# A change to a kernel

A Trainium2 kernel in raw Bass. Each change is traced through the code before it is run; then its result is given, and at the end why.

## The inputs

From the reference program:

~~~python
kernel_name = 'mk_gps_d1_gnn_r8_0aa927'
~~~

The reference program's inputs, by name, type and shape:

~~~text
x: float32 [6250, 256]
src: int32 [200000]
dst: int32 [200000]
L0_gnn_W: float32 [256, 256]
L0_gnn_attn_fc: float32 [4, 128]
L0_gnn_ln_gamma: float32 [256]
L0_gnn_ln_beta: float32 [256]
L0_gnn_ffn_w: float32 [256, 256]
L0_gnn_ffn_b: float32 [256]
L0_mix_Wqkv: float32 [768, 256]
L0_mix_bqkv: float32 [768]
L0_mix_Wproj: float32 [256, 256]
L0_mix_bproj: float32 [256]
L0_mix_temperature: float32 [1, 8, 1, 1]
L0_ffn_gamma: float32 [256]
L0_ffn_beta: float32 [256]
L0_ffn_Wr: float32 [256, 8]
L0_ffn_br: float32 [8]
L0_ffn_W1: float32 [8, 256, 512]
L0_ffn_b1: float32 [8, 512]
L0_ffn_W2: float32 [8, 512, 256]
L0_ffn_b2: float32 [8, 256]
~~~

## The kernel

This version passes the check below. Parts that the changes do not touch are left out, as marked.

~~~python
import math
from contextlib import ExitStack
import numpy as np
import concourse.bass as bass
from concourse import mybir
F32 = mybir.dt.float32
I32 = mybir.dt.int32
BF16 = mybir.dt.bfloat16
ALU = mybir.AluOpType
ACT = mybir.ActivationFunctionType
AX = mybir.AxisListType
P = 128
N = 6250
C = 256
# ... lines 15 to 17 left out
LAST = N - (NT - 1) * P
GH, GD = 4, 64
TW = C + GH
# ... lines 21 to 29 left out
XE, HID = 8, 512
GT = 7
# ... lines 32 to 44 left out
GE = U * P
NGR = -(-E // GE)
STEPS = -(-(NGR + NT - 1) // 4) * 4
LAPS = STEPS // 4
AGT = STEPS - NGR + 1
PLAN = 512
# ... lines 51 to 61 stand in the diff
LN_EPS = 1e-5
SCALE = float(MD) ** 0.25
WIDTH1 = C + 2 * GH
S1_LOADS = 8 + 2 * GH
S4_LOADS = 9
NORMS = 2 * MH + 1
ROOT = math.sqrt(C)
# ... lines 69 to 85 left out
    def __init__(self, engine, sem, idle=None):
        self.engine, self.sem, self.idle, self.count = engine, sem, idle, 0
    def mark(self, instruction):
        instruction.then_inc(self.sem, 1)
        self.count = self.count + 1
# ... lines 91 to 94 left out
    def then(self, instruction, alone=True):
        self.mark(instruction)
        self.settle(alone)
# ... lines 98 to 103 left out
def _build(nc, t, ctx):
    def sb(name, shape, dt=F32):
        return ctx.enter_context(nc.sbuf_tensor(name, shape, dt))
    def sem(name):
        return ctx.enter_context(nc.semaphore(name))
    def over(ap, pattern, offset=0):
        return bass.AP(ap.tensor, ap.offset + offset, [list(ap.ap[0])] + [list(x) for x in pattern])
    table = nc.dram_tensor("table", [NP, TW], F32).ap()
    q_dram = nc.dram_tensor("q_dram", [NP, MH * XD], F32).ap()
    kv_dram = nc.dram_tensor("kv_dram", [NP, PAIRS, KVW], F32).ap()
# ... lines 114 to 120 stand in the diff
    agg = sb("agg", [P, AGT, TW])
    sd_tab = sb("sd_tab", [P, NT, 2 * GH])
    row_tab = sb("row_tab", [P, NT, 2 * GH])
    planes = sb("planes", [P, AGT * 4 * GH])
    row_pl = planes[:, :].bitcast(BF16).rearrange("p (a b n) -> p a b n", a=AGT, b=4)
# ... lines 126 to 131 left out
    away = sb("away", [P, 2, GE], BF16)
# ... lines 133 to 150 left out
    used = [0]
    def carve(*shape, at=None):
        size = int(np.prod(shape))
        start = used[0] if at is None else at
        if at is None:
            used[0] += size
        assert start + size <= ROOM, (start, size)
        v = room[:, start:start + size]
        if len(shape) == 2:
            v = v.rearrange("p (a b) -> p a b", a=shape[0])
        elif len(shape) == 3:
            v = v.rearrange("p (a b c) -> p a b c", a=shape[0], b=shape[1])
        elif len(shape) == 4:
            v = v.rearrange("p (a b c d) -> p a b c d", a=shape[0], b=shape[1], c=shape[2])
        return v
# ... lines 166 to 190 left out
    assert used[0] <= PLAN_AT, used[0]
    used[0] = PLAN_AT
# ... lines 193 to 199 left out
    stage1_end = used[0]
    words = plan[0:1, 0, :].bitcast(I32)
    used[0] = 0
# ... lines 203 to 220 left out
    stage3_end = used[0]
    used[0] = 0
# ... lines 223 to 236 left out
    few = carve(8, XE)
    sums = carve(2, BMAX)
    jacc = carve(2, max(BTILES))
    zidx = carve(len(BATCHES), XE)
    seg_end = carve(XE)
    seg_at = carve(XE)
    jrow = carve(max(BTILES))
# ... lines 244 to 247 left out
    places = carve(2, NT)
    tile_e = carve(TILES)
    tile_r = carve(TILES)
# ... lines 251 to 262 stand in the diff
    stage4_end = used[0]
    assert stage3_end <= stage4_end
    steps_a = col_step[:, :, :].rearrange("p a u -> p (a u)").bitcast(F32)
# ... lines 266 to 269 left out
    b2 = spare[:, :].rearrange("p (e n) -> p e n", e=XE)
    w2 = carve(XE, 4, C)
# ... lines 272 to 281 left out
    zeros = zero_t
    pbank = [ctx.enter_context(nc.psum_tensor(f"bank{i}", [P, 512], F32)) for i in range(8)]
# ... lines 284 to 386 left out
    mask_ready = sem("mask_ready")
    rank_made = sem("rank_made")
    routed = sem("routed")
# ... lines 390 to 398 stand in the diff
    h_done = sem("h_done")
    ye_made = sem("ye_made")
    ye_done = sem("ye_done")
# ... lines 402 to 404 left out
    out_done = [sem(f"out_done{i}") for i in range(4)]
    kv_parts = sem("kv_parts")
    KL = -(-NT // 4)
# ... lines 408 to 424 stand in the diff
        for i in range(GT * (last - first)):
            due_rows[BOFF[b] + BTILES[b] + 2 + i].append(GT * first + i)
    batch_of = [b for b, n in enumerate(BTILES) for _ in range(n)]
    tiles_of = [b for b, (first, last) in enumerate(BATCHES) for _ in range(GT * (last - first))]
    def turn(g, ph):
        return 2 * g + ph if g >= BATCHES[0][1] else BATCHES[0][1] * ph + g
    def ff_bank(g, j):
        return pbank[2 if j % 2 == 0 else 3 if g < BATCHES[0][1] else 0]
    def own(g, pair):
        return pair[g if g < BATCHES[0][1] else 0]
# ... lines 435 to 439 left out
    def _(sp):
# ... lines 441 to 443 left out
        def store_tile(a):
            rows = bass.ds(a.n * P, P)
            sp.wait_ge(proj_copied, a.n + 1)
            sp.dma_start(table[rows, :], whs[:, a.slot, :]).then_inc(st_out[a.slot], 16)
            sp.wait_ge(qkn_done, a.n + 1)
            sp.dma_start(q_dram[rows, :], qs[:, a.slot, :]).then_inc(st_out[a.slot], 16)
            sp.dma_start(kv_dram[rows, :, :], kvs[:, a.slot, :, :]).then_inc(st_out[a.slot], 16)
# ... lines 451 to 460 left out
        def load_row(k):
            if k.after(4):
                sp.wait_ge(rows_taken, k.n - 3)
            sp.dma_start(rows_b[:, k.slot, :], rows_dram[bass.ds(k.n, 1), :].rearrange("a n -> (a n)").partition_broadcast(P)).then_inc(row_in[k.slot], 16)
# ... lines 465 to 473 left out
        def load_k(pair, j, s):
# ... lines 475 to 479 left out
            sp.dma_start(unit_in[:, s, :], kv_dram[bass.ds((4 * j + s) * P, P), pair, :]).then_inc(unit_loaded[s], 16)
        def load_q(q, s):
# ... lines 482 to 485 left out
            sp.dma_start(unit_in[:, s, 0:2 * XD], q_dram[bass.ds(q * P, P), s * 2 * XD:(s + 1) * 2 * XD]).then_inc(unit_loaded[s], 16)
        def store_mix(q):
            sp.wait_ge(mix_copied, q + 1)
            sp.dma_start(mix_dram[bass.ds(q * P, P), :], mixo[:, :]).then_inc(mix_stored, 16)
# ... lines 490 to 494 left out
        early += [(w2[:, e, :, :], t["W2"][e].rearrange("(c p) n -> p c n", p=P), s_w4e) for e in range(XE)]
# ... lines 496 to 527 left out
        def load_table(g):
            if g >= BATCHES[0][1]:
                sp.wait_ge(x1_ready, g)
            sp.dma_start(own(g, g_c)[:, :, :], table[g * TOK:(g + 1) * TOK, 0:C].rearrange("(a p) n -> p a n", p=P)).then_inc(table_loaded[g % 2], 16)
        def load_residual(g):
            full = (GT - 1) * P
            if g >= BATCHES[0][1]:
# ... lines 535 to 546 left out
        def prepare(g, part):
            if part == 1:
                load_residual(g)
            if part == 2:
                load_mix(g)
            if part == 3:
# ... lines 553 to 571 stand in the diff
                sp.wait_ge(out_done[s], 16 * (i // 4))
            if i == 0 or tiles_of[i] != tiles_of[i - 1]:
                sp.wait_ge(x1_stored, 16 * BATCHES[tiles_of[i]][1])
            sp.dma_start(x1_t[:, s, :], x1_dram[i * P:(i + 1) * P, :]).then_inc(x1_in[s], 16)
        def store_rows(i):
            rows = P if i < NT - 1 else LAST
            sp.wait_ge(comb_done, i + 1)
            sp.dma_start(t["out"][i * P:i * P + rows, :], x1_t[0:rows, i % 4, :]).then_inc(out_done[i % 4], 16)
# ... lines 580 to 587 left out
        for e in range(XE // 2, XE):
            sp.dma_start(w1[:, e, :], t["W1x"][e]).then_inc(w1_in, 16)
        store_x1(0)
# ... lines 591 to 601 stand in the diff
                load_first(BOFF.index(n + 3))
            for i in due_rows[n - 3] if n >= 3 else ():
                store_rows(i)
# ... lines 605 to 609 left out
    def _(pool):
        o = Order(pool, pord_s, idle)
        o.mark(pool.memset(ident[:], 0.0))
        o.settle()
        o.mark(pool.affine_select(out=ident[:], in_=ident[:], compare_op=ALU.not_equal, fill=1.0, base=0,
# ... lines 615 to 688 left out
        pool.partition_all_reduce(dmax[:], mxs[:], P, bass.bass_isa.ReduceOp.max).then_inc(s_dmax_all, 1)
        pool.wait_ge(s_sorted_out, 16)
        pool.wait_ge(s_pidx, 1)
        for b in range(4):
            pool.indirect_dma_start(plan[:, b, :].bitcast(I32), None, sorted_dram,
                                    bass.IndirectOffsetOnAxis(ap=pidx[:, b:b + 1], axis=0)).then_inc(s_pgather, 16)
# ... lines 695 to 697 left out
        def take_index(k):
            if k.after(4):
                alone(pool, gathered[k.slot], 16 * U * k.lap)
            pool.tensor_copy(ixbuf[:, k.slot, :].bitcast(I32), col_step[:, bass.ds(k.n, 1), :].rearrange("p a u -> p (a u)")).then_inc(idx_ready, 1)
        def gather(k):
            if k.after(4):
                free = pool.value_load(first_step[0:1, bass.ds(k.n - 3, 1)], min_val=1, max_val=STEPS)
# ... lines 705 to 709 left out
            for u in range(U):
                pool.indirect_dma_start(G[:, k.slot, u, :], None, table,
                                        bass.IndirectOffsetOnAxis(ap=ixbuf[:, k.slot, u:u + 1].bitcast(I32), axis=0)
# ... lines 713 to 730 left out
        pool.partition_all_reduce(mxs[:], dmax[:], P, bass.bass_isa.ReduceOp.max).then_inc(s_mall, 1)
        pool.memset(dsp[:, 16:32], -0.5).then_inc(s_mall, 1)
        pool.iota(jrow[0:1, :], pattern=[[1, max(BTILES)]], base=0, channel_multiplier=0,
# ... lines 734 to 748 left out
        def prepare(g, part):
            if part == 0:
                powers(g, 0)
            if part == 2:
                pool.wait_ge(mix_loaded[g % 2], 16 * (g // 2 + 1))
                mix = own(g, g_c)
                pool.tensor_tensor(mix[:, :, :], mix[:, :, :], b_proj[:, :].unsqueeze(1).to_broadcast([P, GT, C]), ALU.add).then_inc(mix_biased, 1)
            if part == 3:
                powers(g, 1)
            if part == 8:
                b = tiles_of[g * GT]
                pool.wait_ge(routed, g + 1)
                for i in range(GT * g, GT * (g + 1)):
# ... lines 762 to 777 stand in the diff
                pool.wait_ge(comb_done, i - 3)
            for k in range(2):
                pool.indirect_dma_start(yg[:, s, k, :], None, y_dram[b],
# ... lines 781 to 793 stand in the diff
    def _(act):
        o = Order(act, aord_s)
        act.wait_ge(s_prep, 1)
        act.activation(w_h[:, :, C:WIDTH1], pbank[0][:, 0:4 * GH].rearrange("p (c n) -> p c n", c=2), ACT.Copy).then_inc(s_prep_done, 1)
        def load_x(a):
# ... lines 799 to 802 left out
            else:
                act.dma_start(xb[:, a.slot, :], t["x"][bass.ds(a.n * P, P), :]).then_inc(x_loaded[a.slot], 16)
        def stats(a):
# ... lines 806 to 809 left out
            o.then(act.activation(junk[:, 0, :], xb[:, s, :], ACT.Copy, scale=-1.0 / (ROOT * C), accum_out=nmean[:, s, :]))
            act.activation(junk[:, 1, :], xb[:, s, :], ACT.Square, scale=1.0 / ROOT, bias=nmean[:, s, :], accum_out=spread[:, s, :]).then_inc(stats_done, 1)
        def apply(a):
# ... lines 813 to 816 left out
            act.activation(xn[:, s, :], xb[:, s, :], ACT.Identity, scale=rpow[:, s, 2 * MH:NORMS], bias=nbias[:, s, :]).then_inc(xn_done, 1)
        def copy_xt(a):
# ... lines 819 to 822 left out
            act.activation(xnT[:, s, :, :].rearrange("p c n -> p (c n)"), pbank[0 + s][:, 0:2 * P], ACT.Copy).then_inc(xt_copied, 1)
# ... lines 824 to 830 left out
        def scaled(a, part):
# ... lines 832 to 836 left out
            for h in range(MH):
                out = qs[:, s, h * XD:h * XD + MD] if part == 0 else kvs[:, s, h // 2, (h % 2) * XD:(h % 2) * XD + MD]
                j = part * MH + h
                ins = act.activation(out, pbank[2 + s][:, j * MD:(j + 1) * MD], ACT.Copy, scale=rfac[:, s, j:j + 1])
            o.mark(ins)
            if part == 1:
# ... lines 843 to 845 left out
                act.activation(q2[:, :, MD:XD], q2[:, :, 0:x], ACT.Copy)
                act.activation(over(kvs[:, s, 0, :], [[KVW, PAIRS], [XD, 2], [1, x]], MD),
                               over(kvs[:, s, 0, :], [[KVW, PAIRS], [XD, 2], [1, x]]), ACT.Copy).then_inc(qkn_done, 1)
        def copy_proj(a):
# ... lines 850 to 853 left out
            act.activation(kvs[:, s, :, 2 * XD:KVW], pbank[4 + s][:, 0:MH * V1].rearrange("p (a e) -> p a e", a=PAIRS), ACT.Copy)
            act.activation(whs[:, s, :], pbank[6 + s][:, 0:TW], ACT.Copy)
            act.activation(sd_tab[:, bass.ds(a.n, 1), :].rearrange("p a n -> p (a n)"), pbank[6 + s][:, C:WIDTH1], ACT.Copy).then_inc(proj_copied, 1)
# ... lines 857 to 891 left out
        for part in range(2):
# ... lines 893 to 895 left out
        def copy_oht(k):
# ... lines 897 to 899 left out
            i = act.value_load(istep[0:1, bass.ds(k.n, 1)], min_val=0, max_val=AGT - 1)
            o.mark(act.activation(rowt[:, s, :], row_pl[:, bass.ds(i, 1), :, :].rearrange("p a b n -> p (a b n)"), ACT.Copy))
            act.wait_ge(row_in[s], 16 * (k.lap + 1))
            o.mark(act.activation(away[:, s % 2, :], rows_b[:, s, :], ACT.Abs, bias=minus_p[:, 0:1]))
            o.settle()
            act.sem_inc(rows_taken, 1)
            act.activation(OHT[:, s, :, :].rearrange("p u n -> p (u n)"), away[:, s % 2, :], ACT.Relu, scale=-1.0, bias=ones[:, 0:1]).then_inc(oht_done, 1)
# ... lines 907 to 913 left out
        def copy_unit(unit, s, loads):
# ... lines 915 to 917 left out
            act.activation(unit_ps[:, :], unit_in[:, s, 0:2 * XD], ACT.Copy).then_inc(unit_copied, 1)
# ... lines 919 to 952 left out
        def copy_yt():
            act.activation(yT[:, :, :].rearrange("p c n -> p (c n)"), pbank[6][:, 0:2 * P], ACT.Copy).then_inc(yt_copied, 1)
        def copy_yst(q):
            act.wait_ge(y_made, 4 * q + 4)
            for p0 in (0, 64):
                o.mark(act.activation(ysT[p0:p0 + V1, :], pbank[7][p0:p0 + V1, :], ACT.Copy))
            o.settle()
            act.sem_inc(yst_copied, 1)
        def copy_mix(q):
# ... lines 962 to 964 left out
            act.activation(mixo[:, :], pbank[6][:, 0:C], ACT.Copy).then_inc(mix_copied, 1)
        def q_part(q, s):
            first = isinstance(q, int) and q == 0
            for j in range(3):
# ... lines 969 to 973 left out
                act.activation(featT[:, s % 2, lo:lo + w, :].rearrange("p c n -> p (c n)"),
                               pbank[3 + j][:, 0:w * P], ACT.Copy).then_inc(ft_copied, 1)
# ... lines 976 to 985 left out
        for pair in range(PAIRS):
# ... lines 987 to 997 left out
            o.mark(act.activation(kvT[:, 0:512], pbank[5][:, :], ACT.Copy))
            for p0 in (MAIN, MAIN + HEAD2):
                o.mark(act.activation(kvT[:, p0:p0 + HEAD2], pbank[6][:, 0:HEAD2], ACT.Copy))
# ... lines 1001 to 1024 left out
        def copy_transposed(g, ph):
            for j in range(4):
                act.wait_ge(tr_made, turn(g, ph) * 4 + j + 1)
                for c in range(2):
                    w = min(2, GT - 2 * j)
                    o.mark(act.activation(xT[:, c, 2 * j * P:(2 * j + w) * P], pbank[j % 2][:, c * 2 * P:(c * 2 + w) * P], ACT.Copy))
                o.settle()
                act.sem_inc(tr_copied, 1)
        def copy_logits(g):
            act.wait_ge(logt_made, g + 1)
            flat = lT[0:XE, :, :].rearrange("p a n -> p (a n)")
            for hf in range(2):
                o.mark(act.activation(flat[:, hf * (TOK // 2):(hf + 1) * (TOK // 2)], pbank[hf][0:XE, 0:TOK // 2], ACT.Identity, bias=br[0:XE, 0:1]))
            o.settle()
            act.sem_inc(log_copied, 1)
        def prepare(g, part):
            if part == 2:
                copy_transposed(g, 0)
            if part == 5:
                copy_transposed(g, 1)
                copy_logits(g)
            if part == 7:
                act.wait_ge(rexp_ask, g + 1)
                act.activation(rt[:, 7, :, 0], rt[:, 7, :, 0], ACT.Exp).then_inc(rexp_done, 1)
# ... lines 1049 to 1075 stand in the diff
        for g, part in ((0, 2), (1, 2), (0, 5), (1, 5), (0, 7), (1, 7)):
            prepare(g, part)
        act.wait_ge(s_b1, 1)
        for e in range(XE):
            for kc in range(2):
                part = w1[:, e, kc * HID:(kc + 1) * HID]
                o.mark(act.activation(part, part, ACT.Copy, scale=gm[:, kc:kc + 1]))
# ... lines 1083 to 1088 left out
        for n in range(TILES):
            for g, part in due_parts["act"][n]:
                prepare(g, part)
            if n + 1 < TILES:
                copy_tile(n + 1)
            if n + 3 < TILES and n + 3 >= BOFF[batch_of[n + 3]] + 3:
# ... lines 1095 to 1099 left out
    def _(dve):
# ... lines 1101 to 1112 left out
        o.mark(dve.memset(agg[:], 0.0))
# ... lines 1114 to 1119 left out
        for j in range(7):
            o.then(dve.tensor_scalar(flipi[:, 0:1], flip[:, 0:1].bitcast(I32), j, 1, ALU.logical_shift_right, ALU.bitwise_and))
# ... lines 1122 to 1199 left out
        o.then(dve.tensor_scalar(lows[:, 1, :].bitcast(I32), lows[:, 0, :].bitcast(I32), ROWBITS + 7, 63, ALU.logical_shift_right, ALU.bitwise_and))
# ... lines 1201 to 1203 left out
        o.then(dve.tensor_tensor(spots, ident[:, :].unsqueeze(2).to_broadcast([P, P, per_row]),
                                 lows[:, 0, :].unsqueeze(1).to_broadcast([P, P, per_row]), ALU.mult))
# ... lines 1206 to 1244 left out
        part, rest = scratch[:, 0:NT * 8].rearrange("p (t n) -> p t n", t=NT), scratch[:, NT * 8:NT * 16].rearrange("p (t n) -> p t n", t=NT)
# ... lines 1246 to 1314 left out
        def weigh(k, slot):
# ... lines 1316 to 1318 left out
            dve.tensor_tensor(Gw[:, h, :, 0:C].rearrange("p u (h d) -> p u h d", h=GH),
                              G[:, bass.ds(slot, 1), :, 0:C].rearrange("p a u (h d) -> p (a u) h d", h=GH), over_h, ALU.mult).then_inc(gw_done, 1)
# ... lines 1321 to 1336 left out
        def k_features(pair, j, s):
            def used():
# ... lines 1339 to 1344 left out
        def q_features(q, s):
            def used():
# ... lines 1347 to 1446 left out
        def top(values, chosen, best):
            o.then(dve.tensor_reduce(best[:, :, 0], values, AX.X, ALU.max))
            o.then(dve.tensor_tensor(eq, values, best[:, :, 0:1].to_broadcast([P, GT, XE]), ALU.is_equal))
            o.then(dve.tensor_tensor(eq, eq, dsp[:, 32:40].unsqueeze(1).to_broadcast([P, GT, XE]), ALU.mult))
            o.then(dve.tensor_reduce(best[:, :, 1], eq, AX.X, ALU.max))
            o.then(dve.tensor_tensor(chosen, eq, best[:, :, 1:2].to_broadcast([P, GT, XE]), ALU.is_equal))
        def prepare(g, part):
            tiles = slice(g * GT, (g + 1) * GT)
            xg = agg[:, tiles, 0:C]
            gb, gc = own(g, g_b), own(g, g_c)
            if part == 0:
                for hh in range(GH):
                    o.mark(dve.tensor_tensor(xg[:, :, hh * GD:(hh + 1) * GD], xg[:, :, hh * GD:(hh + 1) * GD],
                                             den[:, tiles, hh:hh + 1].to_broadcast([P, GT, GD]), ALU.mult))
# ... lines 1461 to 1478 left out
            if part == 4:
                xn2 = agg[:, tiles, 0:C]
                norm(g, 1, gb, xn2)
                dve.sem_inc(tr_ready, 1)
            if part == 6:
# ... lines 1484 to 1488 left out
                t0 = (g - BATCHES[tiles_of[g * GT]][0]) * GT
# ... lines 1490 to 1506 left out
            if part == 8:
# ... lines 1508 to 1520 left out
                o.then(dve.tensor_tensor(slot[:, :, :], slot[:, :, :], seg_end[:, :].unsqueeze(1).to_broadcast([P, GT, XE]), ALU.add))
                o.then(dve.tensor_tensor(seg_end[:, :], seg_end[:, :], va[:, GT - 1, :], ALU.add))
                t0 = (g - BATCHES[tiles_of[g * GT]][0]) * GT
# ... lines 1524 to 1533 left out
        def segments(b):
            o.mark(dve.tensor_scalar(seg_at[:, :], dsp[:, 8:16], float(SEG[b]), None, ALU.mult))
            o.then(dve.tensor_scalar(seg_end[:, :], dsp[:, 8:16], float(SEG[b]), None, ALU.mult))
        def make_list(b):
            padded, shifted, step = few[:, 1, :], few[:, 2, :].bitcast(I32), few[:, 3, :]
# ... lines 1539 to 1548 stand in the diff
            while d < XE:
                o.mark(dve.tensor_tensor(eb_[:, d:XE], ea[:, d:XE], ea[:, 0:XE - d], ALU.add))
                o.mark(dve.tensor_copy(eb_[:, 0:d], ea[:, 0:d]))
                o.settle()
                ea, eb_ = eb_, ea
                d *= 2
            n = BTILES[b]
            here = slice(BOFF[b], BOFF[b] + n)
            shape = [1, n, XE - 1]
            behind, moved = past[0:1, 0, 0:n * (XE - 1)].rearrange("p (a e) -> p a e", e=XE - 1), past[0:1, 1, 0:n * (XE - 1)].rearrange("p (a e) -> p a e", e=XE - 1)
            o.then(dve.tensor_tensor(behind, jrow[0:1, 0:n].unsqueeze(2).to_broadcast(shape), ea[0:1, 0:XE - 1].unsqueeze(1).to_broadcast(shape), ALU.is_ge))
            o.mark(dve.tensor_reduce(jacc[0:1, 0, 0:n], behind, AX.X, ALU.add))
# ... lines 1561 to 1574 stand in the diff
                o.then(dve.tensor_tensor(picked[:, 0:nt, :], chosen, few[:, 7, :].unsqueeze(1).to_broadcast([P, nt, XE]), ALU.mult))
                o.then(dve.tensor_reduce(sums[:, k, 0:nt], picked[:, 0:nt, :], AX.X, ALU.add))
                o.then(dve.tensor_tensor(sums[:, k, 0:nt], sums[:, k, 0:nt], seats[:, k, 0:nt], ALU.add))
# ... lines 1578 to 1591 stand in the diff
            dve.wait_ge(x1_in[s], 16 * (i // 4 + 1))
            o.then(dve.scalar_tensor_tensor(x1_t[:, s, :], yg[:, s, 0, :], wts[:, i, 0:1], x1_t[:, s, :], ALU.mult, ALU.add))
            dve.scalar_tensor_tensor(x1_t[:, s, :], yg[:, s, 1, :], wts[:, i, 1:2], x1_t[:, s, :], ALU.mult, ALU.add).then_inc(comb_done, 1)
        o.mark(dve.tensor_copy(gn_bb[:, :, :], gn_b[:, :].unsqueeze(2).to_broadcast([P, 2, P])))
        o.settle()
        dve.sem_inc(s_fold, 1)
        o.then(dve.tensor_scalar(dsp[:, 32:40], dsp[:, 8:16], -1.0, float(XE), ALU.mult, ALU.add))
# ... lines 1599 to 1611 left out
        o.then(dve.tensor_tensor(den[:, :, :], mxs[:].unsqueeze(1).to_broadcast([P, NT, GH]), row_tab[:, :, GH:2 * GH], ALU.subtract))
# ... lines 1613 to 1615 left out
        o.then(dve.tensor_tensor(den[:, :, :], den[:, :, :], agg[:, 0:NT, C:TW], ALU.add))
        o.then(dve.reciprocal(den[:, :, :], den[:, :, :]))
        for g, part in ((0, 0), (0, 1), (1, 0), (1, 1), (0, 3), (0, 4), (1, 3), (1, 4), (0, 6), (0, 8), (0, 7), (1, 6), (1, 8)):
            prepare(g, part)
        make_list(0)
        prepare(1, 7)
        segments(1)
        dve.wait_ge(s_b1, 1)
        b1 = w1[:, :, 2 * HID:W1W]
        dve.tensor_tensor(b1, b1, pbank[5][:, 0:4 * XE].rearrange("p (e c) -> p e c", e=XE), ALU.add).then_inc(b1_done, 1)
        dve.wait_ge(s_wb, 16)
        for n in range(ENDS + 2):
            for g, part in due_parts["dve"][n] if n < TILES else ():
                if part == "list":
                    make_list(g)
                    if g + 1 < len(BATCHES):
                        segments(g + 1)
                else:
                    prepare(g, part)
# ... lines 1635 to 1639 left out
    def _(pe):
# ... lines 1641 to 1647 left out
        def transpose_x(a):
# ... lines 1649 to 1652 left out
            for c in range(2):
                ins = pe.transpose(pbank[s][:, c * P:(c + 1) * P], xn[:, s, c * P:(c + 1) * P], ident[:])
            ins.then_inc(xt_made, 1)
        def project(a):
# ... lines 1657 to 1662 left out
            for bank, w, width, bias in ((2, w_qk, 2 * C, b_qk), (4, w_v, MH * V1, b_v), (6, w_h, WIDTH1, None)):
                out = pbank[bank + s][:, 0:width]
                for c in range(2):
                    ins = pe.matmul(out, xnT[:, s, c, :], w[:, c, :], start=(c == 0), stop=(c == 1 and bias is None))
                if bias is not None:
                    ins = pe.matmul(out, row[0:1, :], bias[0:1, 0:width], start=False, stop=True)
# ... lines 1669 to 1688 left out
        for part in range(2):
            pe.wait_ge(s_pint, part + 1)
            for b in range(4):
                if part:
                    pe.wait_ge(s_pTc, b + 1)
                for u in range(U):
                    ins = pe.transpose(pbank[b][:, u * P:(u + 1) * P], planf[:, part, b, u * P:(u + 1) * P], ident[:])
                ins.then_inc(s_pT, 1)
            if part == 0:
                for b in range(4):
                    ins = pe.matmul(pbank[4][0:65, b * P:(b + 1) * P], picks[:, b, :], ident[:], start=True, stop=True)
# ... lines 1700 to 1702 left out
        def open_kv():
            for bnk, w in ((5, MAIN), (6, HEAD2)):
                z = zero_b[:].unsqueeze(1).to_broadcast([P, 4, P]) if w == MAIN else zero_b[:, 0:w]
                pe.matmul(pbank[bnk][:, 0:w], zero_b[:], z, start=True, stop=False, skip_group_check=True)
        def row_scores(k):
# ... lines 1708 to 1713 left out
            pe.matmul(out, ones_b[:], neg_big[:], start=True, stop=False, skip_group_check=True)
            for u in range(U):
                for j in range(4):
                    ins = pe.matmul(out[:, u * w:(u + 1) * w], OHT[:, s, u, :], rowt[:, s, j * w:(j + 1) * w],
                                    start=False, stop=(j == 3), skip_group_check=True)
# ... lines 1719 to 1729 left out
        def kv_part(pair, j, s):
            pe.wait_ge(feat_done, 3 * (NT * pair + 4 * j + s + 1))
            for hh in range(2):
                v1 = unit_in[:, s, 2 * XD + hh * V1:2 * XD + (hh + 1) * V1]
                for bnk, f in ((5, feat[:, s % 2, hh, :]), (6, feat_tail[:, s % 2, hh, :])):
                    ins = pe.matmul(pbank[bnk][HEAD2 * hh:HEAD2 * hh + V1, 0:MAIN if bnk == 5 else HEAD2], v1, f,
                                    start=False, stop=False, skip_group_check=True)
            ins.then_inc(kv_parts, 1)
        def kv_turn(pair):
# ... lines 1739 to 1741 left out
            for c in range(4):
                ins = pe.transpose(pbank[7][:, c * P:(c + 1) * P], kvT[:, c * P:(c + 1) * P], ident[:])
            ins.then_inc(kvc_made, 1)
            pe.wait_ge(kvc_copied, 2 * pair + 1)
            pe.transpose(pbank[7][:, 0:P], kvT[:, MAIN:MAIN + 2 * HEAD2], ident[:]).then_inc(kvc_made, 1)
        def ft_part(q, s):
            first = isinstance(q, int) and q == 0
            pe.wait_ge(feat_done, 3 * (NT * PAIRS + 4 * q + s + 1))
            for j in range(3):
# ... lines 1751 to 1753 left out
                for x in range(4 if j < 2 else 1):
                    src = feat[:, s % 2, j, x * P:(x + 1) * P] if j < 2 else feat_tail[:, s % 2, :, :].rearrange("p h n -> p (h n)")
                    ins = pe.transpose(pbank[3 + j][:, x * P:(x + 1) * P], src, ident[:])
                ins.then_inc(ft_made, 1)
        def y_part(q, s):
# ... lines 1759 to 1762 left out
            pe.matmul(out[0:HEAD2 + V1, :], kv_tail[:, s, :], featT[:, s % 2, 2 * FCH, :], start=True, stop=False, skip_group_check=True)
            for c in range(FCH):
                for hh in range(2):
                    ins = pe.matmul(out[HEAD2 * hh:HEAD2 * hh + V1, :], kvm[:, 2 * s + hh, c, :], featT[:, s % 2, hh * FCH + c, :],
                                    start=False, stop=(c == FCH - 1), skip_group_check=True)
            ins.then_inc(y_made, 1)
        def tail_part(q, s):
            if s == 0:
# ... lines 1771 to 1773 left out
                for j in range(4):
                    ins = pe.transpose(pbank[6][:, j * P:j * P + 64 + V1], ysT[0:64 + V1, j * P:(j + 1) * P], ident[0:64 + V1, 0:64 + V1])
                ins.then_inc(untr_made, 1)
            if s == 1:
                pe.wait_ge(y_done, q + 1)
                for c in range(2):
                    ins = pe.transpose(pbank[6][:, c * P:(c + 1) * P], ysb[:, c * P:(c + 1) * P], ident[:])
# ... lines 1781 to 1828 left out
        def transposes(g, ph):
            pe.wait_ge(tr_ready, turn(g, ph) + 1)
            for j in range(4):
# ... lines 1832 to 1834 left out
                for jj in range(min(2, GT - 2 * j)):
                    for c in range(2):
                        src = agg[:, g * GT + 2 * j + jj, c * P:(c + 1) * P] if ph else own(g, g_c)[:, 2 * j + jj, c * P:(c + 1) * P]
                        ins = pe.transpose(pbank[j % 2][:, (2 * c + jj) * P:(2 * c + jj + 1) * P], src, ident[:])
                ins.then_inc(tr_made, 1)
        def prepare(g, part):
            if part == 2:
                transposes(g, 0)
            if part == 3:
                pe.wait_ge(tr_copied, (turn(g, 0) + 1) * 4)
                if g:
                    pe.wait_ge(ff_copied, g * GT)
                if g >= BATCHES[0][1]:
                    pe.wait_ge(routed, g)
                for j in range(GT):
                    if j >= 2:
                        pe.wait_ge(ff_copied, g * GT + j - 1)
                    for c in range(2):
                        ins = pe.matmul(ff_bank(g, j)[:, 0:C], xT[:, c, j * P:(j + 1) * P], ffw[:, c, :], start=(c == 0), stop=(c == 1))
                    ins.then_inc(ff_made, 1)
            if part == 5:
                pe.wait_ge(ff_made, (g + 1) * GT)
                transposes(g, 1)
                pe.wait_ge(tr_copied, (turn(g, 1) + 1) * 4)
                for hf in range(2):
                    for c in range(2):
                        ins = pe.matmul(pbank[hf][0:XE, 0:TOK // 2], wr[:, c, :], xT[:, c, hf * (TOK // 2):(hf + 1) * (TOK // 2)],
                                        start=(c == 0), stop=(c == 1))
                ins.then_inc(logt_made, 1)
            if part == 6:
                pe.wait_ge(log_copied, g + 1)
                pe.wait_ge(ff_copied, max(g + 1, BATCHES[0][1]) * GT)
                if g:
                    pe.wait_ge(routed, g)
                for j in range(GT):
                    ins = pe.transpose(pbank[2][:, j * XE:(j + 1) * XE], lT[0:XE, j, :], ident[0:XE, 0:XE])
                ins.then_inc(log_made, 1)
            if part == 8:
                pe.wait_ge(mask_ready, g + 1)
                src = both[:, :, :].rearrange("p a e -> p (a e)")
                pe.matmul(pbank[2][:, 64:64 + GT * XE], tri[:, :], src, start=True, stop=True, skip_group_check=True)
                pe.matmul(pbank[2][:, 128:128 + GT * XE], ones[:, :], src, start=True, stop=True, skip_group_check=True).then_inc(rank_made, 1)
        def turn_tile(n):
            s = n % 3
            pe.wait_ge(xs_in[s], 16 * (n // 3 + 1))
# ... lines 1880 to 1907 stand in the diff
            pe.matmul(pbank[2][:, 0:C], gn_bb[:, c, :], ffw[:, c, :], start=(c == 0), stop=(c == 1))
        for c in range(2):
            ins = pe.matmul(pbank[2][0:XE, C:C + 1], wr[:, c, :], bt[:, c:c + 1], start=(c == 0), stop=(c == 1))
        ins.then_inc(s_fold, 1)
        pe.wait_ge(s_fold, 3)
        for g, part in ((0, 2), (0, 3), (1, 2), (1, 3), (0, 5), (0, 6), (1, 5), (0, 8), (1, 6), (1, 8)):
            prepare(g, part)
        pe.wait_ge(w1_in, 16 * XE)
        for e in range(XE):
            for c in range(4):
                for kc in range(2):
                    ins = pe.matmul(pbank[5][:, 4 * e + c:4 * e + c + 1], w1[:, e, kc * HID + c * P:kc * HID + (c + 1) * P], bt[:, kc:kc + 1],
                                    start=(kc == 0), stop=(kc == 1))
# ... lines 1921 to 1924 left out
        for n in range(TILES):
            for g, part in due_parts["pe"][n]:
                prepare(g, part)
# ... lines 1928 to 1933 left out
INPUTS = ("x", "src", "dst", "W", "WT", "attn_fc", "ln_gamma", "ln_beta", "ffn_w", "ffn_b", "WqkvT", "bqkv",
          "WprojT", "bproj", "temp", "gamma", "beta", "Wr", "br", "W1x", "W2", "b2")
def kernel(**inputs):
# ... lines 1937 to 1945 left out
    w1 = _np.asarray(g["W1"]).reshape(XE, 2, P, HID).transpose(0, 2, 1, 3).reshape(XE, P, 2 * HID)
    laid["W1x"] = _np.concatenate([w1, _np.asarray(g["b1"]).reshape(XE, HID // P, P).transpose(0, 2, 1)], axis=2)
    nc = _bacc.Bacc("TRN2", target_bir_lowering=False, num_devices=1)
    arrays, t = {}, {}
    for name in INPUTS:
        a = _np.ascontiguousarray(laid[name])
        arrays["in_" + name] = a
        t[name] = nc.dram_tensor("in_" + name, a.shape, mybir.dt.from_np(a.dtype), kind="ExternalInput").ap()
    t["out"] = nc.dram_tensor("out", (N, C), F32, kind="ExternalOutput").ap()
# ... lines 1955 to 1957 left out
~~~

## The check

Each version is built for the chip and then run in the instruction-level simulator with its race detector on. The run must end, and the outputs must be finite and agree with the reference within bounds. A version can fail by a data race, a semaphore race, a deadlock, NaN or inf, wrong values, a read of memory that it has not written, or a refusal by the build. The simulator fills memory that was never written with NaN and refuses most reads of bytes that still belong to an earlier tile.

## Change 1, to the kernel above

~~~diff
--- before.py
+++ after.py
@@ -51,11 +51,12 @@
 BIG = float(2.0 ** 100)
 ROOM = 29472
 BATCHES = ((0, 2), (2, 5), (5, 7))
-BTILES = [2 * GT * (b - a) + XE - 1 for a, b in BATCHES]
+TT = 2 * P
+BTILES = [2 * GT * (b - a) * P // TT + XE - 1 for a, b in BATCHES]
 BOFF = [sum(BTILES[:i]) for i in range(len(BATCHES))]
 TILES = sum(BTILES)
 BMAX = max(b - a for a, b in BATCHES) * GT
-SEG = [P * (GT * (b - a) + 1) for a, b in BATCHES]
+SEG = [P * GT * (b - a) + TT for a, b in BATCHES]
 TRASH = XE * SEG[-1]
 XROWS = [XE * n + (2 * P if b == len(BATCHES) - 1 else 0) for b, n in enumerate(SEG)]
 W1W = 2 * HID + HID // P
@@ -114,7 +115,7 @@
     mix_dram = nc.dram_tensor("mix_dram", [NP, C], F32).ap()
     x1_dram = nc.dram_tensor("x1_dram", [NP, C], F32).ap()
     xs_dram = [nc.dram_tensor(f"xs_dram{b}", [n, C], F32).ap() for b, n in enumerate(XROWS)]
-    y_dram = [nc.dram_tensor(f"y_dram{b}", [n * P, C], F32).ap() for b, n in enumerate(BTILES)]
+    y_dram = [nc.dram_tensor(f"y_dram{b}", [n * TT, C], F32).ap() for b, n in enumerate(BTILES)]
     rows_dram = nc.dram_tensor("rows_dram", [PLAN, GE], BF16).ap()
     sorted_dram = nc.dram_tensor("sorted_dram", [P * KEYS // GE, GE], I32).ap()
     ident = sb("ident", [P, P])
@@ -251,12 +252,15 @@
     past = lT[:, :, :].rearrange("p a n -> p (a n)")[:, 0:2 * max(BTILES) * (XE - 1)].rearrange("p (a n) -> p a n", a=2)
     w1 = carve(XE, W1W)
     early_at = used[0]
-    x_t = carve(3, C)
-    xT_t = carve(2, 2, P)
-    h_t = carve(2, 4, P)
+    xT_t = carve(2, 2, TT)
     w1_t = carve(2, W1W)
+    carve(2 * GT * C - (used[0] - early_at))
     zero_t = carve(C)
-    y_t = planes[:, 0:3 * C].rearrange("p (a n) -> p a n", a=3)
+    y_t = [planes[:, 0:2 * C].rearrange("p (h n) -> p h n", h=2),
+           away[:, :, :].rearrange("p a n -> p (a n)").bitcast(F32).rearrange("p (h n) -> p h n", h=2)]
+    freed = agg[:, 0:GT * BATCHES[0][1], :].rearrange("p a n -> p (a n)")
+    x_t = freed[:, 0:3 * 2 * C].rearrange("p (a h n) -> p a h n", a=3, h=2)
+    h_t = freed[:, 3 * 2 * C:3 * 2 * C + 2 * 4 * TT].rearrange("p (a c n) -> p a c n", a=2, c=4)
     assert used[0] - C - early_at >= 2 * GT * C
     g_b = [gb, carve(GT, C, at=early_at)]
     g_c = [gc, carve(GT, C, at=early_at + GT * C)]
@@ -390,9 +394,10 @@
     listed = sem("listed")
     placed = sem("placed")
     scattered = sem("scattered")
+    cleared = sem("cleared")
     w1_in = sem("w1_in")
     xs_in = [sem(f"xs_in{i}") for i in range(3)]
-    y_out = [sem(f"y_out{i}") for i in range(3)]
+    y_out = [sem(f"y_out{i}") for i in range(2)]
     xt_made4 = sem("xt_made4")
     xt_copied4 = sem("xt_copied4")
     h_made = sem("h_made")
@@ -408,17 +413,18 @@
     LAPS_K = PAIRS * KL
     assert NT % 4 == 1 and LAPS_K + NT < LAPS - 1
     due_sums = [(12 + a * 160 // NT, a) for a in range(NT)]
-    SKEW = {"dve": {0: 0, 1: 1, 3: 4, 4: 6, 6: 9, 7: 10, 8: 11}, "act": {2: 3, 5: 8, 7: 10}, "pe": {2: 3, 3: 4, 5: 8, 6: 9, 8: 10},
-            "pool": {0: 0, 2: 4, 3: 5, 8: 11}, "sp": {1: 1, 2: 4, 3: 7, 5: 8}}
-    BEGIN = {0: (0, 9, 18), 1: (0, 10)}
+    SKEW = {"dve": {0: 0, 1: 1, 3: 3, 4: 4, 6: 6, 7: 7, 8: 7}, "act": {2: 2, 5: 5, 7: 7}, "pe": {2: 2, 3: 3, 5: 5, 6: 6, 8: 7},
+            "pool": {0: 0, 2: 3, 3: 4, 8: 7}, "sp": {1: 1, 2: 3, 3: 4, 5: 4}}
+    LISTED = 7
+    BEGIN = {0: (0, 5, 10), 1: (0, 8)}
     due_parts = {name: [[] for _ in range(TILES)] for name in SKEW}
     for name, skew in SKEW.items():
         for b, begins in BEGIN.items():
             todo = [(BOFF[b] + at + skew[part], part < 6, g, part) for g, at in zip(range(*BATCHES[b + 1]), begins) for part in skew]
             for n, _, g, part in sorted(todo):
                 due_parts[name][n].append((g, part))
-            if name in ("dve", "pool"):
-                due_parts[name][BOFF[b] + begins[-1] + 11].append((b + 1, "list"))
+            if name in ("dve", "sp"):
+                due_parts[name][BOFF[b] + begins[-1] + LISTED].append((b + 1, "list"))
     ENDS = TILES + GT * (BATCHES[-1][1] - BATCHES[-1][0]) + 2
     due_rows = [[] for _ in range(ENDS + 4)]
     for b, (first, last) in enumerate(BATCHES):
@@ -553,19 +559,27 @@
                 store_x1(g)
             if part == 5 and g + 1 < NG:
                 load_table(g + 1)
+        def clear_ends(b):
+            sp.wait_ge(listed, b + 1)
+            for e in range(XE):
+                r = sp.value_load(zidx[0:1, b, e:e + 1].bitcast(I32), min_val=0, max_val=XE * SEG[b] - TT)
+                sp.dma_start(xs_dram[b][bass.ds(r, TT), :].rearrange("(h p) n -> p h n", p=P),
+                             zeros[:, :].unsqueeze(1).to_broadcast([P, TT // P, C])).then_inc(cleared, 16)
         def load_first(b):
             for n in range(BOFF[b], BOFF[b] + 3):
                 if n == BOFF[b]:
                     sp.wait_ge(listed, b + 1)
-                    sp.wait_ge(scattered, 32 * GT * BATCHES[b][1] + 16 * XE * (b + 1))
+                    sp.wait_ge(scattered, 32 * GT * BATCHES[b][1])
+                    sp.wait_ge(cleared, 16 * XE * (b + 1))
                 if n >= 3:
                     sp.wait_ge(xt_made4, n - 2)
-                r = sp.value_load(tile_r[0:1, n:n + 1].bitcast(I32), min_val=0, max_val=XE * SEG[b] - P)
-                sp.dma_start(x_t[:, n % 3, :], xs_dram[b][bass.ds(r, P), :]).then_inc(xs_in[n % 3], 16)
+                r = sp.value_load(tile_r[0:1, n:n + 1].bitcast(I32), min_val=0, max_val=XE * SEG[b] - TT)
+                sp.dma_start(x_t[:, n % 3, :, :], xs_dram[b][bass.ds(r, TT), :].rearrange("(h p) n -> p h n", p=P)).then_inc(xs_in[n % 3], 16)
         def store_tile(n):
             b = batch_of[n]
             sp.wait_ge(ye_done, n + 1)
-            sp.dma_start(y_dram[b][(n - BOFF[b]) * P:(n - BOFF[b] + 1) * P, :], y_t[:, n % 3, :]).then_inc(y_out[n % 3], 16)
+            rows = y_dram[b][(n - BOFF[b]) * TT:(n - BOFF[b] + 1) * TT, :].rearrange("(h p) n -> p h n", p=P)
+            sp.dma_start(rows, y_t[n % 2][:, :, :]).then_inc(y_out[n % 2], 16)
         def load_x1(i):
             s = i % 4
             if i >= 4:
@@ -591,11 +605,15 @@
         sp.dma_start(b2[:, :, :].rearrange("p e n -> p (e n)"), t["b2"].rearrange("e n -> (e n)").partition_broadcast(P)).then_inc(s_wb, 16)
         store_x1(1)
         load_table(2)
+        clear_ends(0)
         sp.wait_ge(x1_stored, 32)
         load_first(0)
         for n in range(ENDS + 3):
             for g, part in due_parts["sp"][n] if n < TILES else ():
-                prepare(g, part)
+                if part == "list":
+                    clear_ends(g)
+                else:
+                    prepare(g, part)
             if 1 <= n <= TILES:
                 store_tile(n - 1)
             if n + 3 in BOFF:
@@ -762,16 +780,11 @@
                     for k in range(2):
                         pool.indirect_dma_start(xs_dram[b], bass.IndirectOffsetOnAxis(ap=slots[:, k, i:i + 1].bitcast(I32), axis=0),
                                                 agg[:, i, 0:C], None).then_inc(scattered, 16)
-        def clear_ends(b):
-            pool.wait_ge(listed, b + 1)
-            for e in range(XE):
-                pool.indirect_dma_start(xs_dram[b], bass.IndirectOffsetOnAxis(ap=zidx[:, b, e:e + 1].bitcast(I32), axis=0),
-                                        zeros[:, :], None).then_inc(scattered, 16)
         def gather_rows(i):
             b, s = tiles_of[i], i % 4
             if i == 0 or tiles_of[i - 1] != b:
-                for k in range(3):
-                    pool.wait_ge(y_out[k], 16 * len(range(k, BOFF[b] + BTILES[b], 3)))
+                for k in range(2):
+                    pool.wait_ge(y_out[k], 16 * len(range(k, BOFF[b] + BTILES[b], 2)))
             if i == 0 or tiles_of[i - 1] != b:
                 pool.wait_ge(placed, b + 1)
             if i >= 4:
@@ -781,13 +794,9 @@
                                         bass.IndirectOffsetOnAxis(ap=places[:, k, i:i + 1].bitcast(I32), axis=0)).then_inc(yg_in[s], 16)
         for g, part in ((0, 0), (1, 0), (0, 2), (0, 3), (1, 2), (1, 3), (0, 8), (1, 8)):
             prepare(g, part)
-        clear_ends(0)
         for n in range(ENDS):
             for g, part in due_parts["pool"][n] if n < TILES else ():
-                if part == "list":
-                    clear_ends(g)
-                else:
-                    prepare(g, part)
+                prepare(g, part)
             for i in due_rows[n]:
                 gather_rows(i)
     @block.scalar
@@ -1049,27 +1058,28 @@
         def copy_tile(n):
             act.wait_ge(xt_made4, n + 1)
             if n >= 2:
-                act.wait_ge(h_made, n - 1)
-            act.activation(xT_t[:, n % 2, :, :].rearrange("p c n -> p (c n)"), pbank[3][:, 0:2 * P], ACT.Copy).then_inc(xt_copied4, 1)
+                act.wait_ge(h_made, 2 * (n - 1))
+            act.activation(xT_t[:, n % 2, :, :].rearrange("p c n -> p (c n)"), pbank[3][:, :], ACT.Copy).then_inc(xt_copied4, 1)
         def load_tile(n):
             b = batch_of[n]
-            r = act.value_load(tile_r[0:1, n:n + 1].bitcast(I32), min_val=0, max_val=XE * SEG[b] - P)
+            r = act.value_load(tile_r[0:1, n:n + 1].bitcast(I32), min_val=0, max_val=XE * SEG[b] - TT)
             act.wait_ge(xt_made4, n - 2)
-            act.dma_start(x_t[:, n % 3, :], xs_dram[b][bass.ds(r, P), :]).then_inc(xs_in[n % 3], 16)
+            act.dma_start(x_t[:, n % 3, :, :], xs_dram[b][bass.ds(r, TT), :].rearrange("(h p) n -> p h n", p=P)).then_inc(xs_in[n % 3], 16)
         def hidden(n):
-            act.wait_ge(h_made, n + 1)
-            if n >= 2:
-                act.wait_ge(ye_made, n - 1)
-            for c in range(4):
-                ins = act.activation(h_t[:, n % 2, c, :], pbank[4 + n % 2][:, c * P:(c + 1) * P], ACT.Gelu,
-                                     bias=w1_t[:, n % 2, 2 * HID + c:2 * HID + c + 1])
-            ins.then_inc(h_done, 1)
+            for part in range(2):
+                act.wait_ge(h_made, 2 * n + part + 1)
+                if part == 0 and n >= 2:
+                    act.wait_ge(ye_made, n - 1)
+                for c in range(2 * part, 2 * part + 2):
+                    ins = act.activation(h_t[:, n % 2, c, :], pbank[4 + part][:, (c % 2) * TT:(c % 2 + 1) * TT], ACT.Gelu,
+                                         bias=w1_t[:, n % 2, 2 * HID + c:2 * HID + c + 1])
+                ins.then_inc(h_done, 1)
         def take_w1(n):
             if n == 0 or batch_of[n] != batch_of[n - 1]:
                 act.wait_ge(listed, batch_of[n] + 1)
             e = act.value_load(tile_e[0:1, n:n + 1].bitcast(I32), min_val=0, max_val=XE - 1)
             if n >= 2:
-                act.wait_ge(h_done, n - 1)
+                act.wait_ge(h_done, 2 * (n - 1))
             act.activation(w1_t[:, n % 2, :], w1[:, bass.ds(e, 1), :].rearrange("p a n -> p (a n)"), ACT.Copy).then_inc(w1_taken, 1)
         act.wait_ge(eps_ask, 1)
         act.activation(den[:, :, :], den[:, :, :], ACT.Exp).then_inc(eps_done, 1)
@@ -1539,10 +1549,10 @@
             o.mark(dve.tensor_scalar(few[:, 6, :], seg_end[:, :], minus_p[:, 0:1], None, ALU.subtract))
             o.then(dve.tensor_tensor(few[:, 0, :], seg_end[:, :], seg_at[:, :], ALU.subtract))
             o.mark(dve.tensor_copy(zidx[:, b, :].bitcast(I32), few[:, 6, :]))
-            o.then(dve.tensor_scalar(shifted, few[:, 0, :], float(P - 1), None, ALU.add))
-            o.then(dve.tensor_scalar(shifted, shifted, 7, None, ALU.logical_shift_right))
+            o.then(dve.tensor_scalar(shifted, few[:, 0, :], float(TT - 1), None, ALU.add))
+            o.then(dve.tensor_scalar(shifted, shifted, int(math.log2(TT)), None, ALU.logical_shift_right))
             o.then(dve.tensor_copy(padded, shifted))
-            o.mark(dve.tensor_scalar(step, padded, -float(P), float(SEG[b]), ALU.mult, ALU.add))
+            o.mark(dve.tensor_scalar(step, padded, -float(TT), float(SEG[b]), ALU.mult, ALU.add))
             ea, eb_ = few[:, 4, :], few[:, 5, :]
             o.then(dve.tensor_copy(ea, padded))
             d = 1
@@ -1561,14 +1571,14 @@
             o.then(dve.tensor_tensor(moved, behind, step[0:1, 0:XE - 1].unsqueeze(1).to_broadcast(shape), ALU.mult))
             o.mark(dve.tensor_copy(tile_e[0:1, here].bitcast(I32), jacc[0:1, 0, 0:n]))
             o.then(dve.tensor_reduce(jacc[0:1, 1, 0:n], moved, AX.X, ALU.add))
-            o.then(dve.scalar_tensor_tensor(jacc[0:1, 1, 0:n], jrow[0:1, 0:n], float(P), jacc[0:1, 1, 0:n], ALU.mult, ALU.add))
+            o.then(dve.scalar_tensor_tensor(jacc[0:1, 1, 0:n], jrow[0:1, 0:n], float(TT), jacc[0:1, 1, 0:n], ALU.mult, ALU.add))
             o.then(dve.tensor_scalar(jacc[0:1, 0, 0:n], jacc[0:1, 1, 0:n], seg_end[0:1, XE - 1:XE], None, ALU.min))
             o.then(dve.tensor_copy(tile_r[0:1, here].bitcast(I32), jacc[0:1, 0, 0:n]))
             dve.sem_inc(listed, 1)
             nt = GT * (BATCHES[b][1] - BATCHES[b][0])
             t0 = GT * BATCHES[b][0]
             o.then(dve.tensor_tensor(few[:, 7, :], ea, padded, ALU.subtract))
-            o.then(dve.tensor_scalar(few[:, 7, :], few[:, 7, :], float(P), None, ALU.mult))
+            o.then(dve.tensor_scalar(few[:, 7, :], few[:, 7, :], float(TT), None, ALU.mult))
             o.then(dve.tensor_tensor(few[:, 7, :], few[:, 7, :], seg_at[:, :], ALU.subtract))
             for k in range(2):
                 chosen = mask[:, k, 0:nt * XE].rearrange("p (a e) -> p a e", e=XE)
@@ -1578,14 +1588,15 @@
                 o.then(dve.tensor_copy(places[:, k, t0:t0 + nt].bitcast(I32), sums[:, k, 0:nt]))
             dve.sem_inc(placed, 1)
         def second(n):
-            s = n % 3
+            s = n % 2
             if n == 0 or batch_of[n] != batch_of[n - 1]:
                 dve.wait_ge(listed, batch_of[n] + 1)
             e = dve.value_load(tile_e[0:1, n:n + 1].bitcast(I32), min_val=0, max_val=XE - 1)
             dve.wait_ge(ye_made, n + 1)
-            if n >= 3:
-                dve.wait_ge(y_out[s], 16 * (n // 3))
-            dve.tensor_tensor(y_t[:, s, :], pbank[6 + n % 2][:, 0:C], b2[:, bass.ds(e, 1), :].rearrange("p a n -> p (a n)"), ALU.add).then_inc(ye_done, 1)
+            if n >= 2:
+                dve.wait_ge(y_out[s], 16 * (n // 2))
+            dve.tensor_tensor(y_t[s][:, :, :], pbank[6 + s][:, :].rearrange("p (h n) -> p h n", h=2),
+                              b2[:, bass.ds(e, 1), :].to_broadcast([P, 2, C]), ALU.add).then_inc(ye_done, 1)
         def combine(i):
             s = i % 4
             dve.wait_ge(yg_in[s], 32 * (i // 4 + 1))
@@ -1880,28 +1891,31 @@
             if n >= 1:
                 pe.wait_ge(xt_copied4, n)
             for c in range(2):
-                ins = pe.transpose(pbank[3][:, c * P:(c + 1) * P], x_t[:, s, c * P:(c + 1) * P], ident[:])
+                for h in range(2):
+                    ins = pe.transpose(pbank[3][:, c * TT + h * P:c * TT + (h + 1) * P], x_t[:, s, h, c * P:(c + 1) * P], ident[:])
             ins.then_inc(xt_made4, 1)
         def first(n):
             pe.wait_ge(w1_taken, n + 1)
             pe.wait_ge(xt_copied4, n + 1)
-            if n >= 2:
-                pe.wait_ge(h_done, n - 1)
-            for c in range(4):
-                for kc in range(2):
-                    ins = pe.matmul(pbank[4 + n % 2][:, c * P:(c + 1) * P], w1_t[:, n % 2, kc * HID + c * P:kc * HID + (c + 1) * P],
-                                    xT_t[:, n % 2, kc, :], start=(kc == 0), stop=(kc == 1), skip_group_check=True)
-            ins.then_inc(h_made, 1)
+            for part in range(2):
+                if n >= 1:
+                    pe.wait_ge(h_done, 2 * (n - 1) + part + 1)
+                for c in range(2 * part, 2 * part + 2):
+                    for kc in range(2):
+                        ins = pe.matmul(pbank[4 + part][:, (c % 2) * TT:(c % 2 + 1) * TT], w1_t[:, n % 2, kc * HID + c * P:kc * HID + (c + 1) * P],
+                                        xT_t[:, n % 2, kc, :], start=(kc == 0), stop=(kc == 1), skip_group_check=True)
+                ins.then_inc(h_made, 1)
         def second(n):
             if n == 0 or batch_of[n] != batch_of[n - 1]:
                 pe.wait_ge(listed, batch_of[n] + 1)
             e = pe.value_load(tile_e[0:1, n:n + 1].bitcast(I32), min_val=0, max_val=XE - 1)
-            pe.wait_ge(h_done, n + 1)
+            pe.wait_ge(h_done, 2 * (n + 1))
             if n >= 2:
                 pe.wait_ge(ye_done, n - 1)
-            for c in range(4):
-                ins = pe.matmul(pbank[6 + n % 2][:, 0:C], h_t[:, n % 2, c, :], w2[:, bass.ds(e, 1), c, :].rearrange("p a n -> p (a n)"),
-                                start=(c == 0), stop=(c == 3))
+            for h in range(2):
+                for c in range(4):
+                    ins = pe.matmul(pbank[6 + n % 2][:, h * C:(h + 1) * C], h_t[:, n % 2, c, h * P:(h + 1) * P],
+                                    w2[:, bass.ds(e, 1), c, :].rearrange("p a n -> p (a n)"), start=(c == 0), stop=(c == 3), skip_group_check=True)
             ins.then_inc(ye_made, 1)
         pe.wait_ge(s_fold, 1)
         for c in range(2):
~~~

### Trace

1. Hunks, in order.
- Constants: `TT = 256`. `BTILES` becomes 21, 28, 21 (was 35, 49, 35). `BOFF` is 0, 21, 49 and `TILES` is 70. `SEG` is 2048, 2944, 2048.
- DRAM: `y_dram` gets 256-row tiles.
- Carving: `x_t` and `h_t` move into `agg` (`freed`). `xT_t` and `w1_t` now start at `early_at`. `y_t` uses `planes` and `away`.
- Semaphores: `cleared` is new and `y_out` has two entries.
- Schedule: new `SKEW`, `BEGIN`, `LISTED`. The list part goes to SP instead of Pool.
- SP: `clear_ends`, `load_first`, `store_tile`. Pool: `clear_ends` goes, and the `y_out` waits change.
- ACT: `copy_tile`, `load_tile`, `hidden`, `take_w1`. DVE: list arithmetic and `second`. PE: `turn_tile`, `first`, `second`, on banks 3 to 7.

2. Tile counts. Batch 0 holds 1792 tokens with two choices each, 3584 rows. The worst sum of ceilings is floor((3584+8*255)/256) = 21. Batch 1 has 5376 rows, so 21+7 = 28. Both fit.
An expert takes at most 1792 or 2688 rows. Rounded to tiles that is 1792 or 2816, within `SEG`. The clear ends at 1792+256 = 2048 and 2688+256 = 2944, exactly each segment's end. `max_val=XE * SEG[b] - TT` matches.

3. List arithmetic. `step = SEG - 256*padded`, and tile j gets `256*j` plus the steps of earlier experts. For expert e that is e*SEG + 256*(j - tiles before it). The shift is log2(256) = 8. Surplus tiles are clamped to `seg_end` of expert 7, which is the cleared block. The arithmetic holds.

4. Clearing on SP. Partition 0 of `zidx` is `seg_end - minus_p[0]`, the first free row if `minus_p` is minus the partition, as its name and its use as a lane offset say. Eight DMAs give 128 per batch, and `sp.wait_ge(cleared, 16 * XE * (b + 1))` waits for the full total.
Do they meet the Pool scatters? Scatters of live rows write below `seg_end`, clears above it, so those rows are disjoint. Batch 1 is cleared at SP n=17, before `load_first(1)` at n=18. Batch 2 is cleared at n=36, before n=46. The writer of `zeros` is in left-out lines.
ACT's `load_tile(3)` waits for `xt_made4` 1, which follows tile 0's load and hence SP's waits.

5. `x_t` and `h_t` in `agg`. Sizes are 1536 + 2048 = 3584, and `freed` has 14*260 = 3640. Scatters of tiles 0..13 read these bytes; `sp.wait_ge(scattered, 32 * GT * BATCHES[b][1])` is 448 for batch 0, all 28 scatters. PE reads them in `transposes(g, 1)`, before the logits and thus before `listed`. Later groups use tiles 14 and up. Closed.

6. Banks in `first`. For n=0 there is no `h_done` wait. For n=1, part 0 waits for 1 and part 1 for 2, so `hidden(0)` has read bank 4, then bank 5. At n=69 the waits are 137 and 138, matching `hidden(68)`. Each output is 256 fp32, two per bank. The second `start` clears bits only after the first sum is complete, which the Trainium skill (PSUM page) permits, since data stay.
`second` on PE fills both halves of bank 6 or 7; `ye_done` n-1 guards it. The DVE add has one PSUM and one SBUF input, which is legal.

7. Ring waits. `copy_tile(n)` waits for `h_made` 2(n-1), so `first(n-2)` has finished. `take_w1(n)` waits for `h_done` 2(n-1). `hidden(n)` waits for `ye_made` n-1. DVE waits for `y_out[n%2]` at 16*(n//2): n=2 gives 16, n=69 gives 544. Pool for batch 0 waits for 11 and 10 stores, and 11+10 = 21.

8. Could two `y_t` slots deadlock at a batch edge? SP n=18 issues `store_tile(17)`, then `load_first(1)`, whose third load (n=23) waits for `xt_made4` 21, i.e. `turn_tile(20)`. DVE `second(19)` needs store 17, already issued. `second(20)` needs store 18, which is behind SP's wait. `turn_tile(20)` comes ahead of PE `second(20)`, and PE `second(19)` needs only DVE `second(17)`. No cycle appears.
The schedule: DVE part 3 at offset 3 needs Pool part 2, SP part 2 and PE part 3 at the same offset, and SP is then held by earlier stores and by PE part 2 at offset 2. DVE part 7 needs ACT part 7 at offset 7, before that iteration's tile work. Row gathers run 23..36, 51..71 and 72..85, with ENDS = 86. No cycle here either.

9. The carve at `early_at`, in words. Before: `x_t` 0..768, `xT_t` 768..1280, `h_t` 1280..2304, `w1_t` 2304..4360. After: `xT_t` 0..1024, `w1_t` 1024..3080, filler of 504 to 3584. The assert holds with equality. Over the same words lie `g_b[1]` at 0..1792 and `g_c[1]` at 1792..3584.
Thus `w1_t[:, 0, :]` is 1024..2052 and now overlaps `g_b[1]` on 1024..1792. Before, it overlapped only `g_c[1]`.

10. Who still reads `g_b[1]`? `norm(g, 1, gb, xn2)` takes x1 from `gb`, so `store_x1(1)` reads `g_b[1]` by DMA; its body is left out, but no other printed buffer holds x1. Its completion is `x1_stored`, and the printed wait in the prologue is `sp.wait_ge(x1_stored, 32)`, on SP, ahead of `load_first(0)`.
Formerly everything over `g_b[1]` came from that point: `x_t` by SP itself, `xT_t` and `h_t` downstream of `xs_in`. `w1_t` did not need it.

11. What does ACT await before `take_w1(0)`? `act.wait_ge(listed, 1)`, then `value_load`, then the copy into `w1_t[:, 0, :]`. `listed` comes from DVE `make_list(0)`, which follows `prepare(1, 8)`; the printed DVE chain depends on `x1_ready` arithmetic, not on the store's completion. `s_b1` comes from PE after `w1_in`, whose DMAs are issued before the store. The Trainium skill's DMA page says that only a DMA's full completion count means that all its data has landed. So none of these orders the store's read before ACT's write.
One rescue would be `copy_tile(0)` ahead of `take_w1(0)`, since `xt_made4` descends from SP's wait. That order stands in left-out lines 1083 to 1088.

12. Other places. `y_t[1]` over `away` needs 512 words; with GE = 512 it has exactly that, and ACT's last use is long past. The `stage3_end <= stage4_end` assert faces a smaller stage 4, and its total cannot be formed.

13. Weighing. Counts, banks, rings and schedule close. The open place is ACT's first write of `w1_t[:, 0, :]` over the bytes that `store_x1(1)` reads, with `x1_stored` awaited only on SP in the printed lines. The forecast is a data race there, with doubt because the ACT prologue order is unseen.

Verdict before the run: it fails with a data race (chance of passing: 45 in 100).

### Result

The version passed the check.

## Why change 1 passed

A near version produced NaN or inf:

~~~text
NonfiniteError: xs_dram0 has 30976 nan elements, 47.265625%
~~~

From that version to this one (the hunks that bear on the fault; 5 others are left out):

~~~diff
--- before.py
+++ after.py
@@ -559,9 +560,16 @@
             if part == 5 and g + 1 < NG:
                 load_table(g + 1)
+        def clear_ends(b):
+            sp.wait_ge(listed, b + 1)
+            for e in range(XE):
+                r = sp.value_load(zidx[0:1, b, e:e + 1].bitcast(I32), min_val=0, max_val=XE * SEG[b] - TT)
+                sp.dma_start(xs_dram[b][bass.ds(r, TT), :].rearrange("(h p) n -> p h n", p=P),
+                             zeros[:, :].unsqueeze(1).to_broadcast([P, TT // P, C])).then_inc(cleared, 16)
         def load_first(b):
             for n in range(BOFF[b], BOFF[b] + 3):
                 if n == BOFF[b]:
                     sp.wait_ge(listed, b + 1)
-                    sp.wait_ge(scattered, 32 * GT * BATCHES[b][1] + 16 * XE * (b + 1))
+                    sp.wait_ge(scattered, 32 * GT * BATCHES[b][1])
+                    sp.wait_ge(cleared, 16 * XE * (b + 1))
                 if n >= 3:
                     sp.wait_ge(xt_made4, n - 2)
@@ -769,9 +781,4 @@
                         pool.indirect_dma_start(xs_dram[b], bass.IndirectOffsetOnAxis(ap=slots[:, k, i:i + 1].bitcast(I32), axis=0),
                                                 agg[:, i, 0:C], None).then_inc(scattered, 16)
-        def clear_ends(b):
-            pool.wait_ge(listed, b + 1)
-            for e in range(XE):
-                pool.indirect_dma_start(xs_dram[b], bass.IndirectOffsetOnAxis(ap=zidx[:, b, e:e + 1].bitcast(I32), axis=0),
-                                        zeros[:, :], None).then_inc(scattered, 16)
         def gather_rows(i):
             b, s = tiles_of[i], i % 4
~~~

The easiest place to break was the tail behind each expert's rows. A tile is now `TT` = 256 rows, so the load of `bass.ds(r, TT)` can reach 255 rows past `seg_end`. A surplus tile, clamped by `ALU.min` to expert 7's `seg_end`, reads 256 such rows.

`sp.dma_start(xs_dram[b][bass.ds(r, TT), :]...` from `zeros[:, :].unsqueeze(1).to_broadcast([P, TT // P, C])` writes exactly those 256 rows, and `sp.wait_ge(cleared, 16 * XE * (b + 1))` holds the loads until all eight clears have landed.

The near version cleared through a Pool scatter with `zidx[:, b, e:e + 1]` and `zeros[:, :]`, one row per partition: 128 rows. Its message fits: 30976 elements are 121 rows of 256, and 47.265625% of 65536 is 30976, so the access was one 256-row tile. The remaining 135 rows are likely 7 live and 128 cleared. The message names `xs_dram0` but not the reader; the tile load is the likely one.

The deciding rule, that every row a tile loads must have been written, comes from the code and the checker's NaN fill. The new clears start at `seg_end`, where no scatter lands, and end inside the segment.

On a chip. No chip run of this version is shown, and a pass in the simulator leaves that open.

The trace in hindsight. Step 11 went wrong. It said "none of these orders the store's read before ACT's write" and let that carry the forecast, though it named a possible rescue itself. The run reported no race. The printed loop calls `copy_tile(n + 1)`, so `copy_tile(0)` must stand before it. That call waits on `xt_made4`, which needs `xs_in[0]`, and SP issues that load only after `sp.wait_ge(x1_stored, 32)`. If `take_w1(0)` follows it, the overlap is ordered; a wait of ACT itself on `x1_stored` in the left-out lines would order it too, and the pass does not pin which. Treating the doubtful order as an open question, not as the finding, was what the printed lines supported.

Steps 2 and 4 placed the clear correctly, its end at 1792+256 = 2048 and its start at `seg_end`, and counted `cleared`. Step 3 put the clamped surplus tiles on the cleared block. No step asked whether the cleared rows cover a whole tile past the live end, for the last partial tile and the clamped one, which is the real risk. The removed 128-row scatter in the diff pointed there. The arithmetic in steps 2, 3, 5 and 8 recounts correctly.

To carry over. When a change enlarges the row tile that is loaded from a partly filled DRAM segment, check that the padding clear covers a whole new tile from the segment's live end, including clamped surplus tiles; a scatter indexed by one row per partition still writes only 128.
